# A change to a kernel

A Trainium2 kernel in raw Bass for eight cores. Each change is traced through the code before it is run; then its result is given, and at the end why.

## The inputs

From the reference program:

~~~python
kernel_name = 'mk_prb_d1_jaxref_1024_48b3e3'
def setup_inputs(seed: int = 0):
    np.random.seed(seed)
    _w = jnp.asarray
    def _L0_attn_setup():
        import jax, jax.numpy as jnp
        import numpy as np
        B, L, D, N = (2, 2048, 1024, 16)
        H = D // N
        THETA = 10000.0
        def apply_rope(x):
            l, h = (x.shape[-2], x.shape[-1])
            freqs = THETA ** (-jnp.arange(0, h, 2, dtype=jnp.float32) / h)
            ang = jnp.arange(l, dtype=jnp.float32)[:, None] * freqs
            cos, sin = (jnp.cos(ang), jnp.sin(ang))
            x_even = x[..., 0::2]
            x_odd = x[..., 1::2]
            out_even = cos * x_even - sin * x_odd
            out_odd = sin * x_even + cos * x_odd
            return jnp.stack((out_even, out_odd), axis=-1).reshape(x.shape)
        key = jax.random.key(seed)
        ks = jax.random.split(key, 9)
        s = 0.02
        return {'x': jax.random.normal(ks[0], (B, L, D), dtype=jnp.float32), 'Wq': jax.random.normal(ks[1], (D, D), dtype=jnp.float32) * s, 'bq': jax.random.normal(ks[2], (D,), dtype=jnp.float32) * s, 'Wk': jax.random.normal(ks[3], (D, D), dtype=jnp.float32) * s, 'bk': jax.random.normal(ks[4], (D,), dtype=jnp.float32) * s, 'Wv': jax.random.normal(ks[5], (D, D), dtype=jnp.float32) * s, 'bv': jax.random.normal(ks[6], (D,), dtype=jnp.float32) * s, 'Wo': jax.random.normal(ks[7], (D, D), dtype=jnp.float32) * s, 'bo': jax.random.normal(ks[8], (D,), dtype=jnp.float32) * s, 'scale': jnp.ones((1,), dtype=jnp.float32) * H ** (-0.5)}
    _L0_attn_in = _L0_attn_setup()
    def _L0_ffn_setup():
        import jax, jax.numpy as jnp
        import numpy as np
        THRESHOLD = 0.1
        key = jax.random.key(seed)
        k1, k2, k3 = jax.random.split(key, 3)
        B, S, D, E = (4, 4096, 1024, 8)
        inputs = jax.random.normal(k1, (B, S, D), dtype=jnp.float32)
        gate_w = jax.random.normal(k2, (D, E), dtype=jnp.float32) * 0.02
        gate_b = jnp.zeros((E,), dtype=jnp.float32)
        expert_w = jax.random.normal(k3, (E, D, D), dtype=jnp.float32) * 0.02
        expert_b = jnp.zeros((E, D), dtype=jnp.float32)
        return {'inputs': inputs, 'gate_w': gate_w, 'gate_b': gate_b, 'expert_w': expert_w, 'expert_b': expert_b}
    _L0_ffn_in = _L0_ffn_setup()
    _d = {
        "L0_attn_x": _L0_attn_in["x"],
        "L0_attn_Wq": _L0_attn_in["Wq"],
        "L0_attn_bq": _L0_attn_in["bq"],
        "L0_attn_Wk": _L0_attn_in["Wk"],
        "L0_attn_bk": _L0_attn_in["bk"],
        "L0_attn_Wv": _L0_attn_in["Wv"],
        "L0_attn_bv": _L0_attn_in["bv"],
        "L0_attn_Wo": _L0_attn_in["Wo"],
        "L0_attn_bo": _L0_attn_in["bo"],
        "L0_attn_scale": _L0_attn_in["scale"],
        "L0_ffn_gate_w": _L0_ffn_in["gate_w"],
        "L0_ffn_gate_b": _L0_ffn_in["gate_b"],
        "L0_ffn_expert_w": _L0_ffn_in["expert_w"],
        "L0_ffn_expert_b": _L0_ffn_in["expert_b"],
    }
    _x0 = _d["L0_attn_x"]
    _d["L0_attn_x"] = jax.random.normal(jax.random.fold_in(jax.random.key(seed), 1), (16, 2048, 1024), dtype=_x0.dtype)
    del _x0
    return _d
~~~

## The kernel

This version passes the check below. Parts that the changes do not touch are left out, as marked.

~~~python
import numpy as np
from contextlib import ExitStack
import concourse.bass as bass
import concourse.mybir as mybir
from concourse.bass_utils import run_bass_kernel_spmd
F32 = mybir.dt.float32
BF16 = mybir.dt.bfloat16
AF = mybir.ActivationFunctionType
ALU = mybir.AluOpType
AX = mybir.AxisListType
BC = 2
L = 2048
DM = 1024
NH = 16
HD = 64
NP = 8
NWIN = 4
NT = 16
NFC = 8
NQ = 4
NSLOT = 160
FILL = (10, 14)
LAG_V = 4
LAG_T = 2
LAG_W = 6
WIN0 = (0, 2, 6, 12)
def moment_slot(m):
    return {150: 0, 152: 1, 154: 2}.get(m)
def slot_list():
    return [(dc, win, ds) for dc in range(NP) for win in range(NWIN) for ds in range(2 * win + 2)]
def tail_steps(s):
    out = []
    lag = LAG_W if s == 0 else NT
    for k in range(NT + lag):
        if k < NT:
            out.append(("moe", 1, 7, k))
        if s == 0 and 0 <= k - LAG_T < NT:
            out.append(("ln", 0, 0, k - LAG_T))
        if k == lag - 1 and s == 0:
            out.append(("bv", 1, 0, 0))
        if 0 <= k - lag < NT:
            out.append(("wo", 1, 8, k - lag))
    if s == 0:
        for tt in range(NT):
            out.append(("v0", 0, 0, tt))
        out.append(("bv", 0, 0, 0))
    for tt in range(NT):
        out.append(("wo", 0, 8, tt))
    return out
def group_numbers():
    num = {}
    for s in range(BC):
        for icol in range(2):
            for e in range(8):
                if (icol, e) != (1, 7):
                    for tt in range(NT):
                        num[(s, icol, e, tt)] = len(num)
        for kind, icol, e, tt in tail_steps(s):
            if kind in ("moe", "wo"):
                num[(s, icol, e, tt)] = len(num)
    return num
def build_program():
    nc = bass.Bass("TRN2", target_bir_lowering=False, detect_race_conditions=False,
                   dynamic_dma_scratch_size=8192)
    def din(name, shape):
        return nc.dram_tensor(name, list(shape), F32, kind="ExternalInput").ap()
    x_d = din("x", (BC, L, DM))
    wqk_d = din("wqk", (4, 128, 4096))
    wv_d = din("wv", (2, 128, NFC * 512))
    wex_d = din("wex", (9, 2, 128, NFC * 512))
    gw_d = din("gw", (128, 64))
    bqk_d = din("bqk", (128, 16))
    bvz_d = din("bvz", (128, NFC * 9))
    ebx_d = din("ebx", (128, DM))
    gb_d = din("gb", (128, 128))
    ct_d = din("ct", (128, L))
    st_d = din("stb", (128, L))
    tri_d = din("tri", (128, 256))
# ... lines 79 to 82 left out
    out_d = nc.dram_tensor("out", [BC, L, DM], F32, kind="ExternalOutput").ap()
    part_d = nc.dram_tensor("part", [BC, L, 512], F32, kind="Internal").ap()
    rec_d = nc.dram_tensor("rec", [BC * NP, 2 * L], BF16, kind="Internal").ap()
    es = ExitStack()
    def sb(name, shape, dt):
        return es.enter_context(nc.sbuf_tensor("s_" + name, list(shape), dt))
    def sem(name):
        return es.enter_context(nc.semaphore(name))
    xnT = sb("xnT", (128, NFC * L), BF16)
    qo = sb("qo", (128, NP * L), BF16)
    kT = sb("kT", (128, NP * L), BF16)
    kTf = kT[:, :].bitcast(F32)
    qof = qo[:, :].bitcast(F32)
    vh = sb("vh", (128, NT * DM), BF16)
    R1 = sb("R1", (128, 8192), F32)
# ... lines 98 to 101 left out
    W = [sb("w0", (128, 4096), BF16), sb("w1", (128, 4096), BF16)]
    Z = sb("Z", (128, 8192), BF16)
    SM = Z[:, 6144:8192].bitcast(F32)
    XS = sb("XS", (128, 2048), F32)
    sqb = XS[:, :].bitcast(BF16)
    rb = sqb[:, 2048:4096]
    XT = sb("XT", (128, 2048), BF16)
# ... lines 109 to 115 left out
    e32 = sb("e32", (128, 32), BF16)
    bvz = sb("bvz", (128, NFC * 9), BF16)
    ones = sb("ones", (32, 128), BF16)
    one32 = sb("one32", (128, 32), BF16)
# ... lines 120 to 139 left out
    wcol = sb("wcol", (128, 128), F32)
    wbf = sb("wbf", (128, 128), BF16)
    RS = sb("RS", (128, 128), F32)
    RT = sb("RT", (128, 32), F32)
    RR = sb("RR", (128, 32), BF16)
    P = [es.enter_context(nc.psum_tensor("P%d" % i, [128, 512], F32)) for i in range(8)]
    OP, SP = P[6], P[7]
    AI = AF.Identity
    GN = group_numbers()
    SLOTS = slot_list()
    def pt(m, kp, h):
        o = ((m % 3) * 4 + kp * 2 + h) * 512
        return Z[:, o:o + 512]
    def x_tile(s, tt):
        if s == 0:
            src = kTf if tt < 8 else qof
            return src[:, (tt % 8) * 1024:(tt % 8 + 1) * 1024]
        if tt in (0, 9):
            return XS[:, 0:1024]
        return kTf[:, ((tt - 1) % 9) * 1024:((tt - 1) % 9 + 1) * 1024]
    def done_in(m):
        first = sum(FILL) * (m // 2) + (FILL[0] if m % 2 else 0)
        return range(first // 8, (first + FILL[m % 2]) // 8)
    s_id = sem("id")
    s_gw = sem("gw_")
    s_cb = sem("cb")
    s_cf = sem("cf")
    s_ms = sem("ms")
    s_wv = [sem("wv0"), sem("wv1")]
    s_w = [sem("wl0"), sem("wl1")]
    s_cs = sem("cs")
    s_x = [sem("x%d" % i) for i in range(NT)]
    s_bn = sem("bn")
    s_ag = sem("ag")
    s_ep = sem("ep")
    s_va = sem("va")
    s_rs = sem("rs")
    s_nm = sem("nm")
    s_xn = sem("xn")
    s_tp = sem("tp")
    s_xt = sem("xt")
    s_vp = sem("vp")
    s_ve = sem("ve")
    s_gl = sem("gl")
# ... lines 184 to 201 left out
    s_dg = sem("dg_")
    s_nb = sem("nb")
    s_ng = sem("ng")
    s_g = sem("g_")
    s_gx = sem("gx")
    s_wb = sem("wb")
    s_wt = sem("wt")
    s_wa = sem("wa")
    s_sc = sem("sc")
    s_ex = sem("ex")
    s_mk = sem("mk")
    s_av = sem("av")
    s_ob = sem("ob")
    s_sm = sem("sm")
    s_sd = [sem("sd0"), sem("sd1")]
    s_ra = sem("ra")
    s_rr = sem("rr")
    s_rd = sem("rd")
    s_rb = sem("rb_")
    s_on = sem("on")
    s_mo = sem("mo")
    s_ac = sem("ac")
    s_ax = [sem("ax%d" % i) for i in range(4)]
    s_ps = [sem("ps0"), sem("ps1")]
    s_pl = [sem("pl%d" % i) for i in range(4)]
    s_bz = sem("bz")
    s_eb = sem("eb")
    s_o1 = sem("o1")
    s_o0 = sem("o0")
    def half_no(s, t, qd, half):
        return ((s * 2 + t) * NQ + qd) * 2 + half
    def item_no(s, t, qd, win):
        return ((s * 2 + t) * NQ + qd) * NWIN + win
    def load_no(s, kind, icol, e):
        if kind == "qk":
            return s * 22 + e
        return s * 22 + (4 + icol * 8 + e if e < 8 else 21 - icol)
    def sent_to(w):
        n = w // 4
        return (n * 6 + (2, 0, 6, 0)[w % 4]) if w % 2 == 0 else n * 8 + (0, 4, 0, 8)[w % 4]
    def sum_rows(win):
        return ((0, 0), (0, 1)) if win == 0 else ((0, 0), (0, 1), (1, 0), (1, 1))
    def win_no(s, dc, win):
        return (s * NP + dc) * NWIN + win
    def tensor_program(t):
        def transposes(s, tt):
            n = s * NT + tt
            t.wait_ge(s_xn, n + 1)
            if n >= 2:
                t.wait_ge(s_xt, n - 1)
            bank = P[2 + tt % 2][:, :].bitcast(BF16)
            for fc in range(NFC):
                mm = t.transpose(bank[:, fc * 128:(fc + 1) * 128],
                                 XT[:, (tt % 2) * 1024 + fc * 128:(tt % 2) * 1024 + (fc + 1) * 128],
                                 idb[:, :])
            mm.then_inc(s_tp, 1)
        def v_group(s, half, tt):
            g = s * 32 + half * NT + tt
# ... lines 260 to 265 left out
            bank = P[4 + tt % 2]
            for fc in range(NFC):
                mm = t.matmul(bank[:, 0:512], xnT[:, fc * L + tt * 128: fc * L + (tt + 1) * 128],
                              Z[:, half * 4096 + fc * 512: half * 4096 + fc * 512 + 512],
                              start=(fc == 0), stop=(fc == NFC - 1))
            mm.then_inc(s_vp, 1)
        def gate(s, tt):
            if s > 0 and tt == 0:
                t.wait_ge(s_ob, win_no(s, 0, 0))
                t.wait_ge(s_sm, win_no(s, 0, 0))
            for fc in range(NFC):
                mm = t.matmul(P[7][:, tt * 8:(tt + 1) * 8],
                              xnT[:, fc * L + tt * 128: fc * L + (tt + 1) * 128],
                              gws[:, fc * 8:(fc + 1) * 8], start=(fc == 0), stop=(fc == NFC - 1))
            if tt == NT - 1:
                mm.then_inc(s_gl, 1)
        def stats(h):
            t.wait_ge(s_sq, h + 1)
            if h > 0:
                t.wait_ge(s_sr, h)
            o = (h % 2) * 2048
            for eo in range(2):
                for w2 in range(2):
                    mm = t.matmul(P[6][32 * w2:32 * w2 + 32, 0:512], e32[:, :],
                                  sqb[:, o + eo * 1024 + w2 * 512: o + eo * 1024 + w2 * 512 + 512],
                                  start=(eo == 0), stop=(eo == 1))
            mm.then_inc(s_sp, 1)
        def wait_weights(ld):
            t.wait_ge(s_w[ld % 2], 16 * (ld // 2 + 1))
        def group(s, icol, e, tt):
            g = GN[(s, icol, e, tt)]
            bank = P[g % 2]
            if tt == 0:
                wait_weights(load_no(s, "ex", icol, e))
            if g >= 2:
                t.wait_ge(s_ac, g - 1)
            wsl = W[load_no(s, "ex", icol, e) % 2]
            src = xnT if e < 8 else qo
            if e == 8:
                t.wait_ge(s_wa, 2 * (s + 1))
                t.wait_ge(s_eb, 2 - icol)
                t.matmul(bank[:, 0:512], aug[:, tt * 128:(tt + 1) * 128],
                         ebx[:, icol * 512:(icol + 1) * 512], start=True, stop=False)
                if icol == 1 and tt == 0:
                    t.wait_ge(s_on, NP * (s + 1))
            for fc in range(NFC):
                mm = t.matmul(bank[:, 0:512], src[:, fc * L + tt * 128: fc * L + (tt + 1) * 128],
                              wsl[:, fc * 512:(fc + 1) * 512],
                              start=(fc == 0 and e < 8), stop=(fc == NFC - 1))
                if fc == NFC - 1:
                    mm.then_inc(s_mo, 1)
                yield
        def experts(s):
            for icol in range(2):
                for e in range(8):
                    if (icol, e) != (1, 7):
                        for tt in range(NT):
                            yield from group(s, icol, e, tt)
        def scores(s, m):
            dc, win, ds = SLOTS[m]
            mg = s * NSLOT + m
            for kp in range(2):
                kc = ds * 2 + kp
                off = max(0, (kc - 4 * win) * 128)
                if mg > 0:
                    t.wait_ge(s_ex, 2 * (mg - 1) + kp + 1)
                for h in range(2):
                    mm = t.matmul(P[2 + kp * 2 + h][:, off:512],
                                  kT[h * 64:h * 64 + 64, dc * L + kc * 128: dc * L + (kc + 1) * 128],
                                  qo[h * 64:h * 64 + 64, dc * L + win * 512 + off: dc * L + (win + 1) * 512],
                                  start=True, stop=True)
                mm.then_inc(s_sc, 1)
        def values(s, m):
            dc, win, ds = SLOTS[m]
            mg = s * NSLOT + m
            if ds == 0 and win_no(s, dc, win) > 0:
                t.wait_ge(s_ob, win_no(s, dc, win))
                t.wait_ge(s_sm, win_no(s, dc, win))
            for kp in range(2):
                kc = ds * 2 + kp
                off = max(0, (kc - 4 * win) * 128)
                t.wait_ge(s_ex, 2 * mg + kp + 1)
                if kc >= 4 * win:
                    t.wait_ge(s_mk, win_no(s, dc, win) * 4 + kc - 4 * win + 1)
                vb = kc * DM + dc * 128
                for q in range(4):
                    t.matmul(OP[q * 32:q * 32 + 32, off:512], vh[:, vb + q * 32:vb + q * 32 + 32],
                             pt(m, kp, q // 2)[:, off:512], start=kc == 0, stop=kc == 4 * win + 3)
            for kp in range(2):
                kc = ds * 2 + kp
                off = max(0, (kc - 4 * win) * 128)
                for h in range(2):
                    r = h * 32 if win == 0 else kp * 64 + h * 32
                    mm = t.matmul(SP[r:r + 32, off:512], one32[:, :], pt(m, kp, h)[:, off:512],
                                  start=ds == 0 and (kp == 0 or win > 0),
                                  stop=ds == 2 * win + 1 and (kp == 1 or win > 0))
            last = ds == 2 * win + 1
            if last:
                mm.then_inc(s_av, 1)
        t.wait_ge(s_id, 16)
        for s in range(BC):
# ... lines 367 to 378 left out
            for tq in range(2):
                for qd in range(NQ):
                    ld = load_no(s, "qk", 0, tq * 2 + qd // 2)
                    if qd % 2 == 0:
                        wait_weights(ld)
                    for win in range(NWIN):
                        it = item_no(s, tq, qd, win)
                        b = (it % 2) * 2
                        if it >= 2:
                            t.wait_ge(s_t4, it - 1)
                        if s > 0 and tq == 0 and qd == 0:
                            t.wait_ge(s_ac, GN[(s - 1, 0, 8, NT - 1)] + 1)
                        for eo in range(2):
                            wo = ((qd % 2) * 2 + eo) * 1024
                            for fc in range(NFC):
                                mm = t.matmul(P[b + eo][:, 0:512],
                                              W[ld % 2][:, wo + fc * 128: wo + (fc + 1) * 128],
                                              xnT[:, fc * L + win * 512: fc * L + (win + 1) * 512],
                                              start=(fc == 0), stop=(fc == NFC - 1))
                            mm.then_inc(s_po if eo else s_pe, 1)
                        if win % 2 == 1:
                            h = half_no(s, tq, qd, win // 2)
                            if h > s * 16:
                                stats(h - 1)
            for tt in range(NT):
                v_group(s, 1, tt)
                if tt == 3:
                    stats(s * 16 + 15)
                if tt == 10:
                    t.wait_ge(s_dg, s + 1)
                    t.matmul(P[6][:, 0:16], ones[:, :], dg[:, :],
                             start=True, stop=True).then_inc(s_nb, 1)
                if tt == 13 or tt == 15:
                    r = (tt - 13) // 2
                    t.wait_ge(s_wb, s + 1)
                    t.wait_ge(s_ng, s + 1)
                    if r == 1:
                        t.wait_ge(s_wa, 2 * s + 1)
                    for k in range(8):
                        mm = t.transpose(P[6][:, :].bitcast(BF16)[0:8, k * 128:(k + 1) * 128],
                                         wbf[:, (r * 8 + k) * 8:(r * 8 + k) * 8 + 8], idb[:, :])
                    mm.then_inc(s_wt, 1)
            t.wait_ge(s_mv[0], 16 * 8 * 8 * (s + 1))
            t.wait_ge(s_mv[1], 16 * 8 * 8 * (s + 1))
            t.wait_ge(s_ng, s + 1)
            t.wait_ge(s_ve, 32 * (s + 1))
            t.wait_ge(s_t4, 32 * (s + 1))
            t.wait_ge(s_wa, 2 * (s + 1))
            fill = experts(s)
            for m in range(NSLOT):
                scores(s, m)
                if m % 2 == 0 and m > 0:
                    values(s, m - 2)
                    values(s, m - 1)
                for _ in range(FILL[m % 2]):
                    next(fill)
            values(s, NSLOT - 2)
            values(s, NSLOT - 1)
            for kind, icol, e, tt in tail_steps(s):
                if kind in ("moe", "wo"):
                    for _ in group(s, icol, e, tt):
                        pass
                elif kind == "ln":
                    if tt == 0:
                        t.wait_ge(s_ex, 2 * NSLOT * (s + 1))
                    transposes(s + 1, tt)
                elif kind == "v0":
                    t.wait_ge(s_xt, (s + 1) * NT + tt + 1)
                    v_group(s + 1, 0, tt)
                    gate(s + 1, tt)
                else:
                    wait_weights(load_no(s, "ex", icol, 8))
                    if icol == 1:
                        t.wait_ge(s_ob, win_no(s + 1, 0, 0))
                        t.wait_ge(s_sm, win_no(s + 1, 0, 0))
                    else:
                        t.wait_ge(s_eb, 1)
                    for fc in range(NFC):
                        mm = t.matmul(P[6][0:9, 0:512], bvz[:, fc * 9:(fc + 1) * 9],
                                      W[load_no(s, "ex", icol, 8) % 2][:, fc * 512:(fc + 1) * 512],
                                      start=(fc == 0), stop=(fc == NFC - 1))
                    mm.then_inc(s_bz, 1)
    def vector_program(v):
        def moments(s, tt):
            n = s * NT + tt
            xs = x_tile(s, tt)
            b = tt % 2
            v.wait_ge(s_x[tt], 16 * (s + 1))
            if s > 0 and tt == 0:
                v.wait_ge(s_nm, NT * s)
                v.wait_ge(s_rs, NT * s)
                v.wait_ge(s_xn, NT * s)
            v.bn_stats(st12[:, b * 12:b * 12 + 6], xs[:, 0:512])
            v.bn_stats(st12[:, b * 12 + 6:b * 12 + 12], xs[:, 512:1024]).then_inc(s_bn, 1)
            v.wait_ge(s_bn, n + 1)
            v.bn_aggr(mvar[:, tt * 2:tt * 2 + 2], st12[:, b * 12:b * 12 + 12]).then_inc(s_ag, 1)
            v.wait_ge(s_ag, n + 1)
            v.tensor_scalar(lr1[:, tt:tt + 1], mvar[:, tt * 2 + 1:tt * 2 + 2], 1e-5, None,
                            op0=ALU.add).then_inc(s_ep, 1)
            v.wait_ge(s_ep, n + 1)
            v.reciprocal(lr2[:, tt:tt + 1], lr1[:, tt:tt + 1]).then_inc(s_va, 1)
        def shift(s, tt):
            v.wait_ge(s_rs, s * NT + tt + 1)
            v.tensor_scalar(nmr[:, tt:tt + 1], mvar[:, tt * 2:tt * 2 + 1], rstd[:, tt:tt + 1], -1.0,
                            op0=ALU.mult, op1=ALU.mult).then_inc(s_nm, 1)
        def v_out(s, half, tt):
            v.wait_ge(s_vp, s * 32 + half * NT + tt + 1)
            o = tt * DM + half * 512
            v.tensor_copy(vh[:, o:o + 512], P[4 + tt % 2][:, 0:512]).then_inc(s_ve, 1)
        def stat_max(h):
            tq = h // 8 % 2
            col = tq * 8 + h % 8
            v.wait_ge(s_sp, h + 1)
            if h >= 16:
                v.wait_ge(s_m2, h // 16)
            v.reduce_max(stat[:, col:col + 1], P[6][0:64, 0:512], axis=AX.X).then_inc(s_sr, 1)
        def evict(s, icol, e, tt):
            g = GN[(s, icol, e, tt)]
            a = R1[:, tt * 512:(tt + 1) * 512]
            bank = P[g % 2]
            v.wait_ge(s_mo, g + 1)
            if e == 0:
                if tt % 4 == 0:
                    v.wait_ge(s_ax[tt // 4], 64 * (2 * s + icol + 1))
            elif e < 8 or icol == 1:
                v.wait_ge(s_ac, GN[(s, icol, e - 1, tt)] + 1)
            else:
                a = kTf[:, tt * 512:(tt + 1) * 512]
                if tt % 4 == 0:
                    v.wait_ge(s_pl[tt // 4], 64 * (s + 1))
            if e < 8:
                v.scalar_tensor_tensor(a, bank[:, 0:512], wcol[:, tt * 8 + e: tt * 8 + e + 1], a,
                                       op0=ALU.mult, op1=ALU.add).then_inc(s_ac, 1)
            else:
                v.tensor_tensor(a, a, bank[:, 0:512], op=ALU.add).then_inc(s_ac, 1)
        def sums(s, dc, win):
            w = win_no(s, dc, win)
            o = (w % 2) * 512
            v.wait_ge(s_av, w + 1)
            if w >= 2:
                v.wait_ge(s_sd[w % 2], 16 * sent_to(w - 2))
            n = 64 if win == 0 else 128
            v.tensor_copy(SM[0:n, o:o + 512], SP[0:n, 0:512]).then_inc(s_sm, 1)
        def recip(s, dc):
            w = win_no(s, dc, 3)
            p = s * NP + dc
            v.wait_ge(s_sd[0], 16 * sent_to(w - 1))
            v.wait_ge(s_sd[1], 16 * sent_to(w))
            c = (p % 2) * 64
            v.tensor_tensor(RT[:, :], RS[:, c:c + 32], RS[:, c + 32:c + 64], op=ALU.add).then_inc(s_ra, 1)
            v.wait_ge(s_ra, p + 1)
            if p > 0:
                v.wait_ge(s_rd, 16 * p)
            with nc.allow_low_precision(reason="reciprocal in f32 internally, one rounding"):
                v.reciprocal(RR[:, :], RT[:, :]).then_inc(s_rr, 1)
        def scale_out(s, dc):
            p = s * NP + dc
            v.wait_ge(s_rb, 32 * (p + 1))
            v.wait_ge(s_ob, win_no(s, dc, 3) + 1)
            o = qo[:, dc * L:(dc + 1) * L]
            v.tensor_tensor(o, o, rb, op=ALU.mult).then_inc(s_on, 1)
        def mask(s, m, kp):
            dc, win, ds = SLOTS[m]
            kc = ds * 2 + kp
            if kc >= 4 * win:
                off = (kc - 4 * win) * 128
                v.wait_ge(s_ex, 2 * (s * NSLOT + m) + kp + 1)
                o = ((m % 3) * 4 + kp * 2) * 512
                blk = Z[:, o:o + 1024].rearrange("p (h c) -> p h c", h=2)[:, :, off:off + 128]
                v.tensor_tensor(blk, blk, tri[:, :].rearrange("p (h c) -> p h c", h=2),
                                op=ALU.mult).then_inc(s_mk, 1)
# ... lines 550 to 553 left out
        for s in range(BC):
# ... lines 555 to 567 left out
            for tq in range(2):
# ... lines 569 to 573 left out
                for qd in range(NQ):
                    bE = bqk[:, tq * 8 + qd * 2: tq * 8 + qd * 2 + 1]
                    bO = bqk[:, tq * 8 + qd * 2 + 1: tq * 8 + qd * 2 + 2]
                    for win in range(NWIN):
                        it = item_no(s, tq, qd, win)
                        E, O = P[(it % 2) * 2], P[(it % 2) * 2 + 1]
# ... lines 580 to 601 left out
            v.wait_ge(s_m1, s + 1)
            v.tensor_tensor(sthi[:, :], sthi[:, :], stat[0:32, :], op=ALU.max).then_inc(s_m2, 1)
            v.wait_ge(s_m2, s + 1)
            v.reduce_max(stm[:, :], sthi[:, :].rearrange("p (c h) -> p c h", h=2),
# ... lines 606 to 617 left out
            for qd in range(NQ):
                v.wait_ge(s_rt, s + 1)
                mm = v.tensor_scalar(dg[:, qd * 4:(qd + 1) * 4], eye[:, :], stp[:, qd:qd + 1], None,
                                     op0=ALU.mult)
            mm.then_inc(s_dg, 1)
            v.wait_ge(s_gx, s + 1)
            e3 = ge.rearrange("p (t e) -> p t e", e=8)
# ... lines 625 to 631 left out
            v.wait_ge(s_g, gs + 6)
            v.scalar_tensor_tensor(gw1, ge, 0.1, ge, op0=ALU.is_ge, op1=ALU.mult).then_inc(s_g, 1)
            v.wait_ge(s_g, gs + 7)
            v.reduce_sum(g16[:, :], w3, axis=AX.X).then_inc(s_g, 1)
            v.wait_ge(s_g, gs + 8)
            v.reciprocal(g16r[:, :], g16[:, :]).then_inc(s_wb, 1)
            v.wait_ge(s_wb, 3 * s + 1)
            v.tensor_tensor(wcol[:, :].rearrange("p (t e) -> p t e", e=8), w3,
                            g16r[:, :].unsqueeze(2).to_broadcast([128, 16, 8]),
                            op=ALU.mult).then_inc(s_wb, 1)
            v.wait_ge(s_wb, 3 * s + 2)
            v.tensor_copy(wbf[:, :], wcol[:, :]).then_inc(s_wb, 1)
            v.wait_ge(s_nb, s + 1)
            v.tensor_scalar(negm[:, :], P[6][:, 0:16], -1.0, None, op0=ALU.mult).then_inc(s_ng, 1)
            for r in range(2):
                v.wait_ge(s_wt, 2 * s + r + 1)
                v.tensor_copy(aug[0:8, r * 1024:(r + 1) * 1024],
                              P[6][:, :].bitcast(BF16)[0:8, 0:1024]).then_inc(s_wa, 1)
            order = [(icol, e, tt) for icol in range(2) for e in range(8) for tt in range(NT)]
            for m in range(NSLOT):
                dc, win, ds = SLOTS[m]
                if ds == 0 and m > 0:
                    pd, pw, _ = SLOTS[m - 1]
                    sums(s, pd, pw)
                mask(s, m, 0)
                ready = [order[g] for g in done_in(m)]
                evict(s, *ready[0])
                mask(s, m, 1)
                for g in ready[1:]:
                    evict(s, *g)
                if dc > 0:
                    if WIN0[win] + ds == 6:
                        recip(s, dc - 1)
                    if WIN0[win] + ds == 12:
                        scale_out(s, dc - 1)
                if s == 0 and moment_slot(m) is not None:
                    moments(1, moment_slot(m))
            sums(s, NP - 1, NWIN - 1)
            for kind, icol, e, tt in tail_steps(s):
                if kind == "moe":
                    evict(s, icol, e, tt)
                    if tt == (2 if s == 0 else 4):
                        recip(s, NP - 1)
                    if tt == (4 if s == 0 else 10):
                        scale_out(s, NP - 1)
                    if s == 0:
                        shift(1, tt)
                        if tt + 3 < NT:
                            moments(1, tt + 3)
                elif kind == "wo":
                    evict(s, icol, e, tt)
                elif kind == "bv":
                    v.wait_ge(s_bz, 2 - icol)
                    eb = ebx[0:9, icol * 512:(icol + 1) * 512]
                    v.tensor_tensor(eb, eb, P[6][0:9, 0:512], op=ALU.add).then_inc(s_eb, 1)
    def scalar_program(sc):
        def root(s, tt):
            sc.wait_ge(s_va, s * NT + tt + 1)
            sc.activation(rstd[:, tt:tt + 1], lr2[:, tt:tt + 1], AF.Sqrt).then_inc(s_rs, 1)
        def normalise(s, tt):
            n = s * NT + tt
            b = tt % 2
            sc.wait_ge(s_nm, n + 1)
            if n >= 2:
                sc.wait_ge(s_tp, n - 1)
            sc.activation(XT[:, b * 1024:(b + 1) * 1024], x_tile(s, tt), AI,
                          bias=nmr[:, tt:tt + 1], scale=rstd[:, tt:tt + 1]).then_inc(s_xn, 1)
        def spread(s, tt):
            n = s * NT + tt
            sc.wait_ge(s_tp, n + 1)
            if s > 0:
                sc.wait_ge(s_mo, GN[(s - 1, 1, 7, tt)] + 1)
            sc.activation(xnT[:, :].rearrange("p (f l) -> p f l", f=NFC)[:, :, tt * 128:(tt + 1) * 128],
                          P[2 + tt % 2][:, :].bitcast(BF16).rearrange("p (f l) -> p f l", f=NFC),
                          AI).then_inc(s_xt, 1)
        def v_out(s, half, tt):
            sc.wait_ge(s_vp, s * 32 + half * NT + tt + 1)
            o = tt * DM + half * 512
            sc.activation(vh[:, o:o + 512], P[4 + tt % 2][:, 0:512], AI).then_inc(s_ve, 1)
        def out_rows(s, dc, win):
            w = win_no(s, dc, win)
            sl = slice(dc * L + win * 512, dc * L + (win + 1) * 512)
            sc.wait_ge(s_av, w + 1)
            sc.activation(qo[:, sl], OP[:, 0:512], AI).then_inc(s_ob, 1)
        for s in range(BC):
            if s == 0:
# ... lines 718 to 725 left out
            for h in range(s * 16, s * 16 + 16):
# ... lines 727 to 730 left out
                if h % 16 == 0 and s > 0:
                    sc.wait_ge(s_on, NP * s)
                sc.activation(sqb[:, o:o + 1024], stg[:, o:o + 1024], AF.Square)
                sc.activation(sqb[:, o + 1024:o + 2048], stg[:, o + 1024:o + 2048],
# ... lines 735 to 744 left out
            for m in range(NSLOT):
                dc, win, ds = SLOTS[m]
                mg = s * NSLOT + m
                for kp in range(2):
                    off = max(0, (ds * 2 + kp - 4 * win) * 128)
                    sc.wait_ge(s_sc, 2 * mg + kp + 1)
                    for h in range(2):
                        c = dc * 2 + h
                        a = sc.activation(pt(m, kp, h)[:, off:512], P[2 + kp * 2 + h][:, off:512],
                                          AF.Exp, bias=negm[:, c:c + 1])
                    a.then_inc(s_ex, 1)
                if ds == 0 and m > 0:
                    pd, pw, _ = SLOTS[m - 1]
# ... lines 758 to 770 left out
    def pool_program(g):
        def load(ld, src):
            g.dma_start(out=W[ld % 2][:, :], in_=src).then_inc(s_w[ld % 2], 16)
        def load_expert(s, icol, e):
            load(load_no(s, "ex", icol, e), wex_d[e, icol])
        def load_v(half):
            g.dma_start(out=Z[:, half * 4096:(half + 1) * 4096], in_=wv_d[half]).then_inc(s_wv[half], 16)
        g.dma_start(out=idb[:, :], in_=idn_d).then_inc(s_id, 16)
        load_v(0)
        g.dma_start(out=gws[:, :], in_=gw_d).then_inc(s_gw, 16)
        load(0, wqk_d[0])
        for dst, src in ((tri, tri_d), (e32, e32_d), (bvz, bvz_d), (ebx, ebx_d)):
            g.dma_start(out=dst[:, :], in_=src).then_inc(s_cb, 16)
        load(1, wqk_d[1])
        load_v(1)
        for s in range(BC):
            for tq in range(2):
                for qd in range(NQ):
                    for win in range(NWIN):
                        it = item_no(s, tq, qd, win)
                        h = half_no(s, tq, qd, win // 2)
                        so = (h % 2) * 2048 + (win % 2) * 512
                        g.wait_ge(s_t2, it + 1)
                        if h >= 2 and win % 2 == 0:
                            g.wait_ge(s_mv[h % 2], 16 * 8 * (h // 2))
                            g.wait_ge(s_sq, h - 1)
                        g.tensor_tensor(stg[:, so:so + 512], tb[0], tb[1],
                                        op=ALU.subtract).then_inc(s_re, 1)
                        g.wait_ge(s_t4, it + 1)
                        g.tensor_tensor(stg[:, so + 1024:so + 1536], tb[2], tb[3],
                                        op=ALU.add).then_inc(s_ro, 1)
                    if qd % 2 == 1:
                        g.wait_ge(s_po, item_no(s, tq, qd, NWIN - 1) + 1)
                        if tq == 0:
                            load(load_no(s, "qk", 0, 2 + qd // 2), wqk_d[2 + qd // 2])
                        else:
                            load_expert(s, 0, qd // 2)
            for m in range(NSLOT):
                for k in done_in(m):
                    if k % NT == NT - 1:
                        p = k // NT
                        g.wait_ge(s_mo, GN[(s, p // 8, p % 8, NT - 1)] + 1)
                        if p + 2 < 16:
                            load_expert(s, (p + 2) // 8, (p + 2) % 8)
                        else:
                            load_expert(s, 1, 8)
            if s == 0:
                g.wait_ge(s_av, win_no(s, NP - 1, NWIN - 1) + 1)
                load_v(0)
                g.wait_ge(s_on, NP)
                load_v(1)
            g.wait_ge(s_mo, GN[(s, 1, 7, NT - 1)] + 1)
            load_expert(s, 0, 8)
            if s == 0:
                g.wait_ge(s_mo, GN[(s, 1, 8, NT - 1)] + 1)
                load(22, wqk_d[0])
                g.wait_ge(s_mo, GN[(s, 0, 8, NT - 1)] + 1)
                load(23, wqk_d[1])
    def sync_program(y):
        def x_load(s, tt):
            y.dma_start(out=x_tile(s, tt),
                        in_=x_d[s, tt * 128:(tt + 1) * 128, :]).then_inc(s_x[tt], 16)
        def tables():
            y.dma_start(out=Ct, in_=ct_d).then_inc(s_cs, 16)
            y.dma_start(out=St, in_=st_d).then_inc(s_cs, 16)
        def acc_load(s, icol, tt):
            y.dma_start(out=R1[:, tt * 512:(tt + 1) * 512],
                        in_=x_d[s, tt * 128:(tt + 1) * 128,
                                icol * 512:(icol + 1) * 512]).then_inc(s_ax[tt // 4], 16)
        def send_sums(s, dc, win):
            w = win_no(s, dc, win)
            p = s * NP + dc
            o = (w % 2) * 512
            y.wait_ge(s_sm, w + 1)
            if w >= 8 and win == 0:
                y.wait_ge(s_rr, p - 1)
            for kp, h in sum_rows(win):
                c = (p % 2) * 64 + kp * 32 + h * 16 + win * 4
                r = kp * 64 + h * 32
                y.dma_start(out=RS[:, c:c + 4],
                            in_=SM[r:r + 1, o:o + 512].rearrange("o (p j) -> o p j", j=4)
                            ).then_inc(s_sd[w % 2], 16)
        def send_recip(s, dc):
            p = s * NP + dc
            y.wait_ge(s_rr, p + 1)
            y.dma_start(out=rec_d[p].rearrange("(c p j) -> p c j", c=8, j=4),
                        in_=RR[:, :].rearrange("p (c j) -> p c j", j=4)).then_inc(s_rd, 16)
        def spread_recip(s, dc):
            p = s * NP + dc
            y.wait_ge(s_rd, 16 * (p + 1))
            if p > 0:
                y.wait_ge(s_on, p)
            for h in range(2):
                y.dma_start(out=rb[h * 64:h * 64 + 64, :],
                            in_=rec_d[p:p + 1, h * L:(h + 1) * L].to_broadcast([64, L])
                            ).then_inc(s_rb, 16)
        for tt in range(NT):
# ... lines 868 to 873 left out
        for s in range(BC):
            for tq in range(2):
                dst = qo if tq else kT
                for qd in range(NQ):
                    for half in range(2):
# ... lines 879 to 898 left out
            for m in range(NSLOT):
# ... lines 900 to 903 left out
                if dc > 0:
                    if WIN0[win] + ds == 0 and s == 0:
                        y.wait_ge(s_sc, 2 * m)
                        x_load(1, dc)
                    if WIN0[win] + ds == 7:
# ... lines 909 to 911 left out
                if m >= 2:
                    for k in done_in(m - 2):
# ... lines 914 to 918 left out
                        if (icol, e) == (0, 7):
                            y.wait_ge(s_ac, GN[(s, 0, 7, tt)] + 1)
                            y.dma_start(out=part_d[s, tt * 128:(tt + 1) * 128, :],
                                        in_=R1[:, tt * 512:(tt + 1) * 512]).then_inc(s_ps[tt % 2], 16)
            y.wait_ge(s_sc, 2 * NSLOT * (s + 1))
            if s == 0:
                x_load(1, 8)
# ... lines 926 to 928 left out
            def part_load(tt):
                y.dma_start(out=kTf[:, tt * 512:(tt + 1) * 512],
                            in_=part_d[s, tt * 128:(tt + 1) * 128, :]).then_inc(s_pl[tt // 4], 16)
            if s == 0:
                for tt in range(9, NT):
                    y.wait_ge(s_xn, NT + 1 if tt == 9 else NT + tt - 8)
                    x_load(1, tt)
                y.wait_ge(s_xn, 2 * NT)
            for tt in range(NT):
                part_load(tt)
            for kind, icol, e, tt in tail_steps(s):
# ... lines 940 to 942 left out
                elif kind == "wo":
                    y.wait_ge(s_ac, GN[(s, icol, 8, tt)] + 1)
                    src = R1 if icol else kTf
                    y.dma_start(out=out_d[s, tt * 128:(tt + 1) * 128, icol * 512:(icol + 1) * 512],
                                in_=src[:, tt * 512:(tt + 1) * 512]).then_inc(s_o1 if icol else s_o0, 16)
            y.wait_ge(s_o0, 16 * NT * (s + 1))
        y.wait_ge(s_o1, 16 * NT * BC)
# ... lines 950 to 957 left out
def _host_inputs(L0_attn_Wq, L0_attn_bq, L0_attn_Wk, L0_attn_bk, L0_attn_Wv,
# ... lines 959 to 968 left out
    def rows(qd, eo):
        return np.concatenate([(4 * qd + h) * HD + 2 * np.arange(32) + eo for h in range(4)])
# ... lines 971 to 997 left out
    ins["gb"] = np.tile(gb.reshape(1, 8), (128, 16))
# ... lines 999 to 1001 left out
    ins["ct"] = np.ascontiguousarray(np.tile(np.cos(ang).astype(f32).T, (4, 1)))
    ins["stb"] = np.ascontiguousarray(np.tile(np.sin(ang).astype(f32).T, (4, 1)))
# ... lines 1004 to 1028 left out
~~~

## The check

Each version is built for the chip and then run in the instruction-level simulator with its race detector on. The run must end, and the outputs must be finite and agree with the reference within bounds. A version can fail by a data race, a semaphore race, a deadlock, NaN or inf, wrong values, a read of memory that it has not written, or a refusal by the build. The simulator fills memory that was never written with NaN and refuses most reads of bytes that still belong to an earlier tile.

## Change 1, to the kernel above

~~~diff
--- before.py
+++ after.py
@@ -19,7 +19,7 @@
 NFC = 8
 NQ = 4
 NSLOT = 160
-FILL = (10, 14)
+NBETWEEN = 10
 LAG_V = 4
 LAG_T = 2
 LAG_W = 6
@@ -29,7 +29,7 @@
 def slot_list():
     return [(dc, win, ds) for dc in range(NP) for win in range(NWIN) for ds in range(2 * win + 2)]
 def tail_steps(s):
-    out = []
+    out = [("moe", p // 8, p % 8, tt) for p in range(NBETWEEN, 15) for tt in range(NT)]
     lag = LAG_W if s == 0 else NT
     for k in range(NT + lag):
         if k < NT:
@@ -50,11 +50,9 @@
 def group_numbers():
     num = {}
     for s in range(BC):
-        for icol in range(2):
-            for e in range(8):
-                if (icol, e) != (1, 7):
-                    for tt in range(NT):
-                        num[(s, icol, e, tt)] = len(num)
+        for p in range(NBETWEEN):
+            for tt in range(NT):
+                num[(s, p // 8, p % 8, tt)] = len(num)
         for kind, icol, e, tt in tail_steps(s):
             if kind in ("moe", "wo"):
                 num[(s, icol, e, tt)] = len(num)
@@ -158,8 +156,7 @@
             return XS[:, 0:1024]
         return kTf[:, ((tt - 1) % 9) * 1024:((tt - 1) % 9 + 1) * 1024]
     def done_in(m):
-        first = sum(FILL) * (m // 2) + (FILL[0] if m % 2 else 0)
-        return range(first // 8, (first + FILL[m % 2]) // 8)
+        return range(m - 1, m + 1) if m % 2 else range(0)
     s_id = sem("id")
     s_gw = sem("gw_")
     s_cb = sem("cb")
@@ -315,26 +312,44 @@
                 if fc == NFC - 1:
                     mm.then_inc(s_mo, 1)
                 yield
-        def experts(s):
-            for icol in range(2):
-                for e in range(8):
-                    if (icol, e) != (1, 7):
-                        for tt in range(NT):
-                            yield from group(s, icol, e, tt)
-        def scores(s, m):
+        def two_groups(s, j):
+            p, ta = 2 * j // NT, 2 * j % NT
+            icol, e = p // 8, p % 8
+            ld = load_no(s, "ex", icol, e)
+            g = GN[(s, icol, e, ta)]
+            if ta == 0:
+                wait_weights(ld)
+            if g >= 2:
+                t.wait_ge(s_ac, g)
+            def part(tt, fc, lo, start):
+                return t.matmul(P[tt % 2][:, 0:512],
+                                xnT[lo:lo + 64, fc * L + tt * 128: fc * L + (tt + 1) * 128],
+                                W[ld % 2][lo:lo + 64, fc * 512:(fc + 1) * 512],
+                                start=start and fc == 0, stop=not start and fc == NFC - 1)
+            for fc in range(NFC):
+                part(ta, fc, 0, True)
+                part(ta + 1, fc, 64, True)
+                yield
+            for fc in range(NFC):
+                ma = part(ta, fc, 64, False)
+                mb = part(ta + 1, fc, 0, False)
+                if fc == NFC - 1:
+                    ma.then_inc(s_mo, 1)
+                    mb.then_inc(s_mo, 1)
+                yield
+        def scores(s, m, kp):
             dc, win, ds = SLOTS[m]
             mg = s * NSLOT + m
-            for kp in range(2):
-                kc = ds * 2 + kp
-                off = max(0, (kc - 4 * win) * 128)
-                if mg > 0:
-                    t.wait_ge(s_ex, 2 * (mg - 1) + kp + 1)
-                for h in range(2):
-                    mm = t.matmul(P[2 + kp * 2 + h][:, off:512],
-                                  kT[h * 64:h * 64 + 64, dc * L + kc * 128: dc * L + (kc + 1) * 128],
-                                  qo[h * 64:h * 64 + 64, dc * L + win * 512 + off: dc * L + (win + 1) * 512],
-                                  start=True, stop=True)
-                mm.then_inc(s_sc, 1)
+            kc = ds * 2 + kp
+            off = max(0, (kc - 4 * win) * 128)
+            if mg > 0:
+                t.wait_ge(s_ex, 2 * (mg - 1) + kp + 1)
+            for h in range(2):
+                mm = t.matmul(P[2 + kp * 2 + h][:, off:512],
+                              kT[h * 64:h * 64 + 64, dc * L + kc * 128: dc * L + (kc + 1) * 128],
+                              qo[h * 64:h * 64 + 64, dc * L + win * 512 + off: dc * L + (win + 1) * 512],
+                              start=True, stop=True)
+            mm.then_inc(s_sc, 1)
         def values(s, m):
             dc, win, ds = SLOTS[m]
             mg = s * NSLOT + m
@@ -424,13 +439,25 @@
             t.wait_ge(s_ve, 32 * (s + 1))
             t.wait_ge(s_t4, 32 * (s + 1))
             t.wait_ge(s_wa, 2 * (s + 1))
-            fill = experts(s)
-            for m in range(NSLOT):
-                scores(s, m)
-                if m % 2 == 0 and m > 0:
+            scores(s, 0, 0)
+            for j in range(NSLOT // 2):
+                m = 2 * j
+                fill = two_groups(s, j)
+                if m > 0:
                     values(s, m - 2)
                     values(s, m - 1)
-                for _ in range(FILL[m % 2]):
+                scores(s, m, 1)
+                for _ in range(6):
+                    next(fill)
+                scores(s, m + 1, 0)
+                for _ in range(2):
+                    next(fill)
+                scores(s, m + 1, 1)
+                for _ in range(6):
+                    next(fill)
+                if m + 2 < NSLOT:
+                    scores(s, m + 2, 0)
+                for _ in range(2):
                     next(fill)
             values(s, NSLOT - 2)
             values(s, NSLOT - 1)
@@ -650,15 +677,14 @@
             order = [(icol, e, tt) for icol in range(2) for e in range(8) for tt in range(NT)]
             for m in range(NSLOT):
                 dc, win, ds = SLOTS[m]
+                if m > 0:
+                    for g in done_in(m - 1):
+                        evict(s, *order[g])
                 if ds == 0 and m > 0:
                     pd, pw, _ = SLOTS[m - 1]
                     sums(s, pd, pw)
                 mask(s, m, 0)
-                ready = [order[g] for g in done_in(m)]
-                evict(s, *ready[0])
                 mask(s, m, 1)
-                for g in ready[1:]:
-                    evict(s, *g)
                 if dc > 0:
                     if WIN0[win] + ds == 6:
                         recip(s, dc - 1)
@@ -666,14 +692,17 @@
                         scale_out(s, dc - 1)
                 if s == 0 and moment_slot(m) is not None:
                     moments(1, moment_slot(m))
+            for g in done_in(NSLOT - 1):
+                evict(s, *order[g])
             sums(s, NP - 1, NWIN - 1)
             for kind, icol, e, tt in tail_steps(s):
                 if kind == "moe":
                     evict(s, icol, e, tt)
-                    if tt == (2 if s == 0 else 4):
+                    if (icol, e, tt) == (NBETWEEN // 8, NBETWEEN % 8, 5):
                         recip(s, NP - 1)
-                    if tt == (4 if s == 0 else 10):
+                    if (icol, e, tt) == (NBETWEEN // 8, NBETWEEN % 8, 11):
                         scale_out(s, NP - 1)
+                if kind == "moe" and (icol, e) == (1, 7):
                     if s == 0:
                         shift(1, tt)
                         if tt + 3 < NT:
@@ -810,17 +839,18 @@
                     if k % NT == NT - 1:
                         p = k // NT
                         g.wait_ge(s_mo, GN[(s, p // 8, p % 8, NT - 1)] + 1)
-                        if p + 2 < 16:
-                            load_expert(s, (p + 2) // 8, (p + 2) % 8)
-                        else:
-                            load_expert(s, 1, 8)
-            if s == 0:
-                g.wait_ge(s_av, win_no(s, NP - 1, NWIN - 1) + 1)
-                load_v(0)
-                g.wait_ge(s_on, NP)
-                load_v(1)
-            g.wait_ge(s_mo, GN[(s, 1, 7, NT - 1)] + 1)
-            load_expert(s, 0, 8)
+                        load_expert(s, (p + 2) // 8, (p + 2) % 8)
+            for p in range(NBETWEEN, 16):
+                if p == 13 and s == 0:
+                    g.wait_ge(s_av, win_no(s, NP - 1, NWIN - 1) + 1)
+                    load_v(0)
+                    g.wait_ge(s_on, NP)
+                    load_v(1)
+                g.wait_ge(s_mo, GN[(s, p // 8, p % 8, NT - 1)] + 1)
+                if p + 2 < 16:
+                    load_expert(s, (p + 2) // 8, (p + 2) % 8)
+                else:
+                    load_expert(s, 15 - p, 8)
             if s == 0:
                 g.wait_ge(s_mo, GN[(s, 1, 8, NT - 1)] + 1)
                 load(22, wqk_d[0])
~~~

### Trace

1. The hunks, in order.
 - `FILL` becomes `NBETWEEN = 10`.
 - `tail_steps` gains passes p = 10..14. `group_numbers` numbers 10 passes and then the tail.
 - `done_in` gives two groups per odd slot.
 - `experts` becomes `two_groups`: K = 64 halves into P[0] and P[1], with `s_ac`, `s_mo` and `W`.
 - `scores` takes one `kp`, and the tensor loop goes by slot pairs.
 - Vector: evicts move to the start of the next slot, `recip` and `scale_out` move to pass 10, and the shift and moments are limited to pass 15.
 - Pool: weight loads for p = 10..15, with `load_v` placed at p = 13.

2. Numbering. Between: 10 × 16 = 160 groups, and 80 trips × 2 = 160. Tail: 5 × 16 + 16 + 32 = 128. Each s therefore takes 288, an even number. In the between part g = 288s + 16p + tt, so g % 2 = tt % 2. `P[tt % 2]` in `two_groups` and `P[g % 2]` in `evict` name the same bank. The tail runs in the order of `tail_steps` on both engines, so the counts of `s_mo` and `s_ac` follow GN.

3. `two_groups` arithmetic. For j = 0: p = 0, ta = 0. First phase: `part(ta, fc, 0, True)` and `part(ta + 1, fc, 64, True)`. Second phase: rows 64.. of ta, rows 0.. of ta+1. Each group gets 8 + 8 matmuls and covers all 1024 contraction rows once. For j = 79: p = 9, ta = 14. `start` is set only at fc = 0 of phase one, once per bank, so each `first_mm` clears its own bank only. `stop` falls only at the last matmul. The generator yields 16 times and is asked 6 + 2 + 6 + 2 = 16 times; the `s_mo` increments come before the last yield.

4. Operands. Both lhsT `xnT[lo:lo + 64, ...]` and rhs `W[ld % 2][lo:lo + 64, ...]` start at partition 0 or 64, with the output on 128 partitions and 512 columns. `scores` already issues this K = 64, M = 128 shape at both positions. It is legal.

5. Do two row tiles write one bank at once? The Trainium skill's PSUM page warns that different row tiles must not access one bank at the same time. Within a phase the banks differ. At the change of phase, rows 0 wrote P[0] and rows 64 wrote P[1]; next rows 64 write P[0]. After 8 yields the loop issues `scores(s, m + 1, 1)`: rows 0 to P[4], then rows 64 to P[5]. The order is A(rows 0, P0), B(rows 64, P1), S0, S1, then A'(rows 64, P0). A' uses the rows of B and S1, so it follows both, and A was issued before B with the same 512 columns. The TensorE page of the Trainium skill says matmuls start and complete in program order, so A ends no later than B, before A' streams. The mirror case, rows 0 to P[1], comes after A' and S1, with B already behind S1. The two streams do not overlap by this reading; the margin is a scores pair of at least 128 columns. This is the tightest place of the change.

6. Reuse of P[0] and P[1]. `t.wait_ge(s_ac, g)` with g for ta means g-2 and g-1 are evicted, both banks. Trip j = 1: `s_ac` ≥ 2. For s = 1, j = 0: g = 288, all groups of s = 0 evicted, and the kept `s_t4` wait covers the projections. The first tail group, 160, waits for 159, so group 158 is out of P[0]; group 161 waits for 160.

7. `scores` order. The sequence is (0,0), then per pair (m,1), (m+1,0), (m+1,1), (m+2,0). `s_sc` still rises as 2·mg + kp + 1. Each `kp` waits for `2 * (mg - 1) + kp + 1` of `s_ex`, so banks 2/3 or 4/5 have been read by the exponentials of slot m-1.

8. Is `pt` (m % 3) overwritten early, now that (m+2,0) goes out ahead? The exponentials of even slot n follow `scores(n, 0)`, issued in the preceding trip, which began with `values(n-4)` and `values(n-3)`. Slot n-3, the previous owner, has thus been issued earlier on TensorE and completes earlier. For odd n, the same trip begins with `values(n-3)`. Both close on `s_sc`.

9. Deadlock, middle trip m = 80. Tensor needs `s_mk` and `s_ex` of slots 78 and 79. The vector masks those in slots 78 and 79, after evicts of groups 76 and 77, which belong to the trip at 78, already complete. The exponentials of slot 79 follow scores of that trip. Then `two_groups` waits for `s_ac` = 80, and groups 78, 79 are evicted first in vector slot 80. The `sums` after them needs `values` of slot 79, issued at the head of trip 80 before that wait. Window lengths 2·win + 2 are even, so windows start on even slots. `values` with ds = 0 waits for `s_ob` and `s_sm` one trip later than those are produced. The `out_rows` placement is only partly printed, but its `s_av` comes at the head of the trip. No cycle.

10. First and last trips. At m = 0, `done_in` evicts nothing and no values run. At j = 79 the guard skips `scores(160, 0)`. After the loop the vector evicts 158 and 159 and then does `sums`, whose `s_av` comes from `values(s, NSLOT - 1)` ahead of the tail.

11. Weights. Pass p has load number 4 + p. In the slot loop, k = 15 at m = 15 frees pass 0's buffer and loads pass 2; k = 159 loads pass 11. Then p = 10..13 load 12..15, p = 14 loads (1, 8) = number 20, and p = 15 loads (0, 8) = number 21. Numbers rise by one and each load waits for the last reader of its own buffer: `s_mo` for tt = 15 is `mb`, the last matmul of the pair.

12. `load_v` at p = 13. The `s_av` wait follows the last reader of Z as `pt`. `s_on` reaches 8 at `scale_out` in step (1, 2, 11), which is pass 10. Passes 11..14 need no load behind these waits, and pass 15's load comes after. The vector reaches pass 10 on weights loaded in the slot loop, so the wait is met.

13. Tail conditions on the vector. `(icol, e, tt) == (1, 2, 5)` occurs once per s, as does 11. Shift and moments now test `(icol, e) == (1, 7)`, so each tt runs once. Moments 0..2 still come in slots 150, 152, 154, and 3..15 in pass 15. Spreading into `xnT` waits for pass 15 of that tt, which is after passes 10..14.

14. Sync. `done_in(m - 2)` covers groups 0..157, including 112..127 for `part_d`. Its visible wait on `s_ac` is for a group evicted no later than the vector's slot m-1. The loads into R1 for icol 1, the first three lines of the sync tail and the scalar tail are left out. The printed lines cannot show whether any of them acts on every "moe" step; that remains a residual risk.

15. Weighing. Numbers, banks, buffers and waits agree on the printed lines. The riskiest new access is the second phase writing P[0] from rows 64 just after rows 0 wrote it; `scores(s, m + 1, 1)` between the phases and TensorE's completion order close it. The forecast is a pass, with the hidden tail loops as the main doubt.

Verdict before the run: it passes the check (chance of passing: 80 in 100).

### Result

The version failed with a data race.

~~~text
PsumBankConflict: PSUM bank conflict (core 0): PE WRITE(P0) and the earlier PE WRITE(P0) both use PSUM bank 0, partitions 0-31, and nothing orders them: the earlier instruction is PE instruction #1126 and engine PE is only synchronized with PE instructions through #1109. PSUM collision: two Tensor Engine matmuls from different row tiles (stationary operands at SBUF partitions 0 and 64, tiling mode 64x128) write the same PSUM bank quadrant (partitions 0-127 and 0-127) without ordering. The PE array runs different row tiles of one tiling mode concurrently; on trn2 this is NRT error 1004 (PSUM_COLLISION) at 4 or more fp32 columns per matmul and silently wrong sums at 1-2 columns.
Prior Instruction I-1333 :  PE Matmult out=[dt.float32@P0_set:[[512, 128], [1, 512]]] in=[dt.bfloat16@s_w0_set+3584:[[4096, 64], [1, 512]], dt.bfloat16@s_xnT_set+14336:[[16384, 64], [1, 128]]] start_tensor_calc=False stop_tensor_calc=False tile_size=(64, 128) tile_position=(0, 0) 
Current Instruction I-1338 :  PE Matmult out=[dt.float32@P0_set:[[512, 128], [1, 512]]] in=[dt.bfloat16@s_w0_set+262144:[[4096, 64], [1, 512]], dt.bfloat16@s_xnT_set+1048576:[[16384, 64], [1, 128]]] start_tensor_calc=False stop_tensor_calc=False tile_size=(64, 128) tile_position=(64, 0) 
~~~

## Trying a fix

The earlier write, I-1333 (PE #1126), is `part(0, 7, 0, True)`: `W` offset 3584 is 7 * 512 and `xnT` offset 14336 is 7 * 2048. The current write, I-1338, is `part(0, 0, 64, False)`: 262144 is 64 * 4096. Both write all of P[0]. Between them stand I-1334's write to P[1] and `scores(s, 1, 1)`, but no wait that counts #1126; PE knows its own work only through #1109. Step 5 took queue order as enough, yet row tiles at 0 and 64 may run together. The new `two_groups` set this off, and P[1] has the mirror case. The repair needs a completion wait between phases covering both banks. A semaphore on phase one's last pair supplies it, letting the intervening scores issue first; `s_ac` already separates trips.

~~~diff
--- before.py
+++ after.py
@@ -218,4 +218,5 @@
     s_on = sem("on")
     s_mo = sem("mo")
+    s_half = sem("half_")
     s_ac = sem("ac")
     s_ax = [sem("ax%d" % i) for i in range(4)]
@@ -328,7 +329,11 @@
                                 start=start and fc == 0, stop=not start and fc == NFC - 1)
             for fc in range(NFC):
-                part(ta, fc, 0, True)
-                part(ta + 1, fc, 64, True)
+                ma = part(ta, fc, 0, True)
+                mb = part(ta + 1, fc, 64, True)
+                if fc == NFC - 1:
+                    ma.then_inc(s_half, 1)
+                    mb.then_inc(s_half, 1)
                 yield
+            t.wait_ge(s_half, s * NSLOT + 2 * j + 2)
             for fc in range(NFC):
                 ma = part(ta, fc, 64, False)
~~~

Each trip adds two to `s_half`, and 80 trips make 160, so the wait `s * NSLOT + 2 * j + 2` counts exactly both last writes of phase one before either bank changes row tile. Both increments are issued before the wait and depend on nothing after it, so it adds no cycle. One semaphore is added. The remaining doubt is a second fault hidden until now, likely in the left-out tail loops over `moe` steps. Chance of passing: 80 in 100.

The patched version passed the check.

The run confirms that ordering the two phases in both banks clears the message, and no second fault showed, so the forecast's doubt about the left-out tail loops did not come true; the patched version was not run on a chip. The patch cures the fault. TensorE now waits between the phases; within a phase the two row tiles still write different banks with no wait between them. Given in-order completion, the increment on `ma` is more than needed, since the one on `mb` covers both writes.

## Why change 1 failed

The rule that decides the case is that row tiles of one tiling mode run concurrently, so queue order does not order their writes to one bank. The message gives it, and the PSUM page agrees that software must synchronise them. The only wait between the two writes, on `s_ex` inside `scores(s, m + 1, 1)`, counts exponentials whose scores were issued before phase one ended. Before the change, `group` used all 128 rows for every matmul of P[0] and P[1].

A run on a chip could be harmed: at 512 columns the PSUM page gives error 1004 on overlap. Whether these two overlap was not run on a chip.

The trace in hindsight. Step 5 found the exact place and quoted the warning, then closed it with "so A ends no later than B, before A' streams". In-order completion gives that A ends no later than B; it does not give that A' starts after either. The step took row occupancy to make A' wait for B's drain, and added "a scores pair of at least 128 columns" as a margin, which is a timing guess and no ordering. The printed `two_groups` has no wait after the first loop. That sufficed before the run.

`scores` also uses rows 0 and 64, but sends them to separate banks, `P[2 + kp * 2 + h]`, so it was no precedent for two row tiles in one bank.

Step 5 closes the mirror case in P[1] by the same unsound argument, and step 15 repeats the false closure. Step 9 also has a slip that does not change its conclusion: groups 76 and 77 belong to the trip at m = 76, not 78. Step 4's legality finding stands. Step 14's doubt about left-out lines is not borne out: the patched version passed with those lines unchanged.

To carry over. When matmuls from different row tiles of one tiling mode write the same PSUM bank and quadrant, accumulating or not, look for a wait before the later write that counts the completion of the earlier one; in-order TensorE issue and completion do not keep the two from overlapping.
